# A change to a kernel

A Trainium2 kernel in raw Bass. Each change is traced through the code before it is run; then its result is given, and at the end why.

## The inputs

The reference program's inputs, by name, type and shape:

~~~text
x: float32 [2, 256, 512]
ctx_4096: float32 [2, 512, 512]
L0_attn_Wq: float32 [512, 512]
L0_attn_Wk: float32 [512, 128]
L0_attn_Wv: float32 [512, 128]
L0_attn_Wo: float32 [512, 512]
L0_xattn_Wq: float32 [512, 512]
L0_xattn_bq: float32 [512]
L0_xattn_Wk: float32 [512, 512]
L0_xattn_bk: float32 [512]
L0_ffn_w_gate: float32 [1376, 512]
L0_ffn_w_up: float32 [1376, 512]
L0_ffn_w_down: float32 [512, 1376]
~~~

## The kernel

This version passes the check below. Parts that the changes do not touch are left out, as marked.

~~~python
from contextlib import ExitStack
import numpy as np
import concourse.bass as bass
from concourse import mybir
F32 = mybir.dt.float32
F32R = mybir.dt.float32r
F16 = mybir.dt.float16
BF16 = mybir.dt.bfloat16
ALU = mybir.AluOpType
ACT = mybir.ActivationFunctionType
AX = mybir.AxisListType
P = 128
B, T, D = 2, 256, 512
TT = B * T // P
KD = D // P
HEADS, KV, DH = 32, 8, 16
GROUP = HEADS // KV
NG = B * KV
CTX = 512
PT = CTX // P
INNER = 1376
IT = 11
# ... lines 23 to 29 stand in the diff
INTER_SCALE = 1.0 / 16
def inner_rows(it):
    return P if it < IT - 1 else LAST
def decoder_layer(nc, x_d, ctx_d, ctxT_d, wqkv_d, wo_d, xwq_d, xwk_d, bq_d, bk_d,
                  gate_d, up_d, down_d, ident_d, mask_d, rope_d, out_d):
    stack = ExitStack()
    with stack:
        def sb(name, shape, dt=F32, where=stack):
            return where.enter_context(nc.sbuf_tensor(name, shape, dt))
# ... lines 39 to 43 left out
        def sem(name):
            return stack.enter_context(nc.semaphore(name))
        x = sb("x", [P, TT, D])
        xn = sb("xn", [P, 2, D])
# ... lines 48 to 64 left out
        wo, wo_r = sb_twice("wo", [P, KD, D])
        xwq, xwq_r = sb_twice("xwq", [P, KD, D])
# ... lines 67 to 84 left out
        wqkv_lo0 = sb("wqkv_lo0", [P, QKV], F32R, places)
        places.close()
        ctx_cols = sb("ctx_cols", [P, KD, T])
# ... lines 88 to 94 stand in the diff
        vaug = sb("vaug", [P, TT, KV, 2 * DH])
        stat = sb("stat", [P, 2, 6])
# ... lines 97 to 103 stand in the diff
        neground = sb("neground", [P, 1])
        mx = sb("mx", [P, 2, 2, 2, 2])
        mT = sb("mT", [2 * GROUP, 2, P], F32R)
        oT = sb("oT", [P, 2, T])
        rden = sb("rden", [P, 2, 2, GROUP])
        part = sb("part", [P, 3, 5])
# ... lines 110 to 124 left out
        raw = sb("raw", [P, IT * D], F32, raw_scope)
# ... lines 126 to 134 left out
        ks = sb("ks", [P, B, KV, T], F32R, early)
# ... lines 136 to 164 left out
        wqkv_lo1 = sb("wqkv_lo1", [P, QKV], F32R, places)
        places.close()
        ctx_tok[1] = sb("ctx_tok1", [P, 2, D])
# ... lines 168 to 173 stand in the diff
        wqkv_in = [sem(f"wqkv_in{k}") for k in range(KD)]
        const_in, xw_in, wo_in, raw_in = (
            sem("const_in"), sem("xw_in"), sem("wo_in"), sem("raw_in"))
        ones_placed, k_low_copied = sem("ones_placed"), sem("k_low_copied")
        k_placed, q_placed = [sem(f"k_placed{b}") for b in range(B)], [
            [sem(f"q_placed{b}{t}") for t in range(2)] for b in range(B)]
        ctxT_in, ctx_in = [sem(f"ctxT_in{b}") for b in range(B)], [sem(f"ctx_in{b}") for b in range(B)]
# ... lines 181 to 190 stand in the diff
        tab_ps, tab_sb, w_high, w_low = sem("tab_ps"), sem("tab_sb"), sem("w_high"), sem("w_low")
        qkv_ps, rope_read, roped_ready = sem("qkv_ps"), sem("rope_read"), sem("roped_ready")
        hi_ready, lo_ready = sem("hi_ready"), sem("lo_ready")
        vT_sb, v_ps, v_sb = sem("vT_sb"), sem("v_ps"), sem("v_sb")
        side_full = [sem(f"side_full{s}") for s in range(4)]
        side_read = [sem(f"side_read{s}") for s in range(4)]
        column_ps, column_read = sem("column_ps"), sem("column_read")
        split_hi, split_lo, evacuated_hi = sem("split_hi"), sem("split_lo"), sem("evacuated_hi")
        smax_ps, max_done, mT_ps, m_sb = sem("smax_ps"), sem("max_done"), sem("mT_ps"), sem("m_sb")
        sT_ps, exp_done, causal_done = sem("sT_ps"), sem("exp_done"), sem("causal_done")
        pv_ps, pv_sb, oT_ps, norm_done = sem("pv_ps"), sem("pv_sb"), sem("oT_ps"), sem("norm_done")
# ... lines 202 to 243 left out
        def wait_whole(eng, w, c):
            if (w, c) in POOL_CHUNKS:
                eng.wait_ge(pool_whole, POOL_CHUNKS.index((w, c)) + 1)
# ... lines 247 to 282 stand in the diff
                 ("g", 1, 1), ("low", "ctx", 0), ("ffn", 4), ("high", "ctx", 2), ("high", "ctx", 3),
                 ("xs", 2), ("low", "ctx", 1), ("low", "ctx", 2), ("xs", 3), ("low", "ctx", 3), ("xpT", 2),
# ... lines 285 to 292 stand in the diff
            return ps[:, bank_of, T:T + 1]
        def column_no(piece):
            return [COLUMN_AT[n] for n in COLUMNS].index(piece) + 1
        def beside(it, slot):
            return BESIDE[it][slot]
        in_bank = ("u", "a", "c", "cc", "wo", "xT", "g", "xs", "xpT", "xo")
        SIDE_BANKS = (6, 7, 1, 0)
        side_at, used = {}, [0] * len(SIDE_BANKS)
# ... lines 301 to 311 left out
        def side_bank(*piece):
            return ps[:, SIDE_BANKS[side_at[piece][0]], :]
        def wait_side(eng, *piece):
            s, n = side_at[piece]
            eng.wait_ge(side_full[s], n + 1)
        def wait_side_read(eng, *piece):
# ... lines 318 to 323 stand in the diff
        def wait_split(eng, name):
            eng.wait_ge(split_lo, 1 + max(n for n, s in enumerate(SPLITS) if s[0] == name))
        def low_part(name):
            return split[name][2]
        def side_done(*piece):
            return side_read[side_at[piece][0]]
        def whole(eng, unit, w, c):
# ... lines 331 to 339 left out
        def _(sp):
            def load_x(t):
                b, q = divmod(t, 2)
                sp.dma_start(x[:, t, :], x_d[b, q * P:(q + 1) * P, :]).then_inc(x_in[t], 16)
            for t in range(TT):
                load_x(t)
                if t == 1:
                    sp.dma_start(ident[:, :], ident_d).then_inc(ident_in, 16)
            for k in range(KD):
# ... lines 349 to 361 stand in the diff
                    if not high:
                        sp.wait_ge(k_low_copied, b + 1)
                    for c in copies:
                        for o in range(2):
                            src = (roped_hi if high else roped_lo)[:, 0, o, b * T:(b + 1) * T]
                            sp.dma_start(ks[2 * c + o:P:8, b, :, :].bitcast(F32), src.bitcast(F32)
                                         ).then_inc(k_placed[b], 16)
            def scatter_q(pair, b, o):
                if o == 0 and pair == 1:
                    sp.wait_ge(q_zeroed[b], 1)
                for high, copies in ((True, (0, 1)), (False, (2,))):
                    sp.wait_ge(hi_ready if high else lo_ready, 2 * pair + o + (3 if high else 1))
# ... lines 374 to 394 left out
            for i in range(NG):
# ... lines 396 to 398 left out
                if i == 6:
                    for b in range(B):
                        for t in range(2):
                            sp.wait_ge(q_placed[b][t], 16 * 6)
                    sp.dma_start(wo[:, :, :], wo_d.rearrange("(k p) n -> p k n", p=P)).then_inc(wo_in, 16)
                if i == CTX_LOAD:
                    sp.wait_ge(sT_ps, KV)
                    load_context(0)
# ... lines 407 to 413 stand in the diff
                        lo = k * INNER // D
                        hi = min((k + 1) * INNER // D, IT - 1)
                        sp.dma_start(raw[:, lo * D:hi * D].rearrange("p (k n) -> p k n", k=hi - lo),
                                     down_d[lo * P:hi * P, :].rearrange("(k p) n -> p k n", p=P)
                                     ).then_inc(raw_in, 16)
                        if k == KD - 1:
                            sp.dma_start(raw[0:LAST, (IT - 1) * D:IT * D], down_d[(IT - 1) * P:INNER, :]
                                         ).then_inc(raw_in, 16)
            sp.wait_ge(sT_ps, NG)
            load_context(1)
            for t in range(TT):
                b, q = divmod(t, 2)
                sp.wait_ge(out_ready, t + 1)
                sp.dma_start(out_d[b, q * P:(q + 1) * P, :], x[:, t, :]).then_inc(out_stored, 16)
            sp.wait_ge(out_stored, 16 * TT)
        @block.gpsimd
        def _(pool):
            nc.gpsimd.memset(neghalf[:, :], -0.5).then_inc(consts_set, 1)
            nc.gpsimd.memset(ones[:, :], 1.0).then_inc(consts_set, 1)
            nc.gpsimd.memset(vaug[:, :, :, DH:2 * DH], 1.0).then_inc(consts_set, 1)
            pool.wait_ge(consts_set, 3)
            def root(n):
# ... lines 436 to 445 stand in the diff
            pool.wait_ge(const_in, 16 * 4)
            for c in range(2):
                for z in range(2):
                    nc.gpsimd.tensor_copy(angles[:, c, :, z, :, :], rope[:, :, c, 8 * c:8 * c + 8].unsqueeze(
                        3).broadcast_to([P, 2, 8, 8])).then_inc(angles_set, 1)
            root(2)
            root(3)
            for n in range(3 * KD):
                kind, k = divmod(n, KD)
                pool.wait_ge(w_high, n + 1)
                for to, w, high in zip(packed(kind, low_weights(k)), loaded(kind, wqkv[:, k, :]), packed(kind, wqkv_hi[:, k, :])):
                    ins = nc.gpsimd.tensor_tensor(to, w, high.bitcast(F32), ALU.subtract)
                ins.then_inc(w_low, 1)
            pool.wait_ge(const_in, 16 * 4)
            pool.wait_ge(ident_in, 16)
            nc.gpsimd.tensor_copy(identb[:, :], ident[:, :]).then_inc(bkbc_set, 1)
# ... lines 462 to 469 stand in the diff
                        whole(pool, nc.gpsimd, *piece[1:])
                    if piece[0] in ("wo", "xo"):
                        root(norm_no(1 if piece[0] == "wo" else 2, piece[1]))
            for it in range(NG + 4):
                i = it - 2
                if 0 <= i < NG:
# ... lines 476 to 486 left out
        def _(act):
            act.dma_start(rope[:, :, :, :], rope_d).then_inc(const_in, 16)
            act.dma_start(maskf[:, :], mask_d).then_inc(const_in, 16)
            act.dma_start(bqk[:, 0, :], bq_d).then_inc(const_in, 16)
            act.dma_start(bqk[:, 1, :], bk_d).then_inc(const_in, 16)
            def tile_T(t):
# ... lines 493 to 503 stand in the diff
                for to, w in zip(packed(kind, wqkv_hi[:, k, :]), loaded(kind, wqkv[:, k, :])):
                    ins = nc.scalar.copy(to, w)
                ins.then_inc(w_high, 1)
            def high_keys(b):
                cols = slice(b * T, (b + 1) * T)
                act.wait_ge(roped_ready, 2 * b + 2)
                for to in (slice(0, 64), slice(64, P)):
                    nc.scalar.copy(roped_hi[to, 0, :, cols], turned[0:64, 0, :, cols]).then_inc(hi_ready, 1)
            def copy_low_keys(b):
                cols = slice(b * T, (b + 1) * T)
# ... lines 514 to 520 left out
            def high_roped(pair, o):
                act.wait_ge(roped_ready, 2 * pair + o + 3)
                if pair == 2:
                    for b in range(B):
                        act.wait_ge(k_placed[b], 16 * 6)
# ... lines 526 to 533 stand in the diff
                nc.scalar.activation(to, raw[0:rows, at:at + n], ACT.Abs,
                                     accum_out=part[0:rows, w, c:c + 1]).then_inc(abs_done, 1)
            def ternary(w, c):
# ... lines 537 to 540 left out
                nc.scalar.activation(tern_target(w)[0:rows, at:at + n], raw[0:rows, at:at + n], ACT.Sign,
                                     bias=neground[0:rows, :]).then_inc(tern_ready, 1)
            def xattn_prob(t):
# ... lines 544 to 546 left out
                nc.scalar.activation(xprob[:, t % 2, :], side_bank("xs", t), ACT.Exp, bias=xnb[:, t:t + 1],
                                     scale=D ** -0.5, accum_out=xsum[:, t:t + 1]).then_inc(side_done("xs", t), 1)
# ... lines 549 to 555 left out
            def ffn_high(n):
# ... lines 557 to 560 left out
                nc.scalar.copy(in_hi[0:r, n % 3, :], inter[0:r, n % 2, :]).then_inc(in_hi_ready, 1)
            def side(pieces):
                for piece in pieces:
                    kind, arg = piece[0], piece[1:]
                    if kind == "high":
                        name, k = arg
# ... lines 567 to 573 stand in the diff
                    if kind in ("a", "cc", "g", "xpT"):
                        wait_side(act, *piece)
                    if kind == "a":
                        m, half = arg
                        nc.scalar.copy(amat[:, m, half * T:(half + 1) * T], side_bank(*piece)[:, 0:T]
# ... lines 579 to 586 stand in the diff
                        ternary(*arg)
                    elif piece in EVACUATED:
                        if kind == "cc":
# ... lines 590 to 615 left out
                    elif kind == "g":
                        b, half = arg
# ... lines 618 to 625 left out
                    elif kind == "xpT":
                        t = arg[0]
                        nc.scalar.copy(xprobT[:, t % 2, :, :], side_bank(*piece).rearrange("p (k q) -> p k q", k=PT)
                                       ).then_inc(side_done(*piece), 1)
                    elif kind == "ffn":
# ... lines 631 to 633 left out
            act.wait_ge(consts_set, 3)
            nc.scalar.mul(neground[:, :], neghalf[:, :], 2.0 * ROUND).then_inc(neground_set, 1)
# ... lines 636 to 652 stand in the diff
            high_weights(2, 0)
            high_weights(2, 1)
# ... lines 655 to 693 left out
        def _(dve):
# ... lines 695 to 701 left out
            def stats(n):
                s = n % 4
                link(nc.vector.bn_stats(stat[:, n % 2, :], x[:, tile_of(n), :]))
                link(nc.vector.bn_aggr(mv[:, s, :], stat[:, n % 2, :]))
                if n >= TT:
                    dve.wait_ge(rstd_ready, n - 1)
                nc.vector.tensor_scalar(veps[:, s:s + 1], mv[:, s, 1:2], EPS, None, ALU.add).then_inc(var_ready, 1)
# ... lines 709 to 715 stand in the diff
                dve.wait_ge(xnT_high, t + 1)
                cols = slice(t * P, (t + 1) * P)
                nc.vector.tensor_tensor(xnT_lo[:, :, cols], bank(t).rearrange("p (k q) -> p k q", k=KD),
                                        xnT_hi[:, :, cols].bitcast(F32), ALU.subtract).then_inc(xnT_low, 1)
            def turn(src, to, to_sin, rows, blocks):
                for c, out in ((0, to), (1, to_sin)):
                    nc.vector.tensor_tensor(out, src, tab[0:rows, c, :].unsqueeze(1).broadcast_to([rows, blocks, T]),
                                            ALU.mult).then_inc(rope_read, 1)
            def rotate_keys(b):
                dve.wait_ge(qkv_ps, b + 1)
                dve.wait_ge(tab_sb, 1)
                cols = slice(b * T, (b + 1) * T)
# ... lines 728 to 733 left out
            def low_keys(b):
                cols = slice(b * T, (b + 1) * T)
# ... lines 736 to 738 left out
            def rotate(pair):
# ... lines 740 to 750 left out
                nc.vector.tensor_tensor(cos[:, 1, :], cos[:, 1, :], sin[:, 0, :], ALU.add).then_inc(roped_ready, 1)
            def low_roped(pair):
                s = pair % 2
                for o in range(2):
                    dve.wait_ge(hi_ready, 2 * pair + o + 3)
                    if pair == 2 and o == 0:
                        for b in range(B):
# ... lines 758 to 776 stand in the diff
            low_keys(1)
            rotate(1)
# ... lines 779 to 781 left out
            nc.vector.tensor_tensor_reduce(stat[:, 0, 0:KD], bqk[:, 0, :], bqk[:, 1, :], 1.0, 0.0,
                                           ALU.mult, ALU.add, dotp[:, :]).then_inc(dot_ready, 1)
# ... lines 784 to 787 left out
                nc.vector.tensor_scalar(scl[:, w:w + 1], column(("sum", w)), 1.0 / (D * INNER), None,
                                        ALU.mult).then_inc(column_read, 1)
# ... lines 790 to 795 left out
            def add_self(t):
                wait_side(dve, "wo", t)
                nc.vector.tensor_tensor(x[:, t, :], x[:, t, :], side_bank("wo", t), ALU.add
                                        ).then_inc(side_done("wo", t), 1)
                wait_side_read(dve, "wo", t)
                stats(norm_no(1, t))
            def before(layer, t):
                n = norm_no(layer, t) - 2
                if n >= TT:
                    wait_side(dve, "xT", 1 + (n - TT) % 4 // 2, tile_of(n))
                else:
# ... lines 807 to 813 stand in the diff
                    wait_side(dve, "xpT", t - 2)
                link(nc.vector.tensor_tensor_reduce(xprob[:, t % 2, :], xn[:, norm_no(1, t) % 2, :], ubc[:, :], 1.0,
                                                    0.0, ALU.mult, ALU.add, xr[:, t:t + 1]))
                link(nc.vector.tensor_tensor(xr[:, t:t + 1], xr[:, t:t + 1], cvec[:, KD:KD + 1], ALU.add))
            def x_bias(t):
                c = slice(t, t + 1)
                wait_side(dve, "xs", t)
                link(nc.vector.tensor_reduce(xmx[:, c], side_bank("xs", t), AX.X, ALU.max))
                link(nc.vector.tensor_tensor(xmx[:, c], xmx[:, c], xr[:, c], ALU.add))
                link(nc.vector.tensor_tensor(xnb[:, c], xr[:, c], xmx[:, c], ALU.subtract))
                nc.vector.tensor_scalar(xnb[:, c], xnb[:, c], D ** -0.5, None, ALU.mult).then_inc(xnb_ready, 1)
# ... lines 825 to 828 left out
                nc.vector.scalar_tensor_tensor(out=x[:, t, :], in0=side_bank("xo", t), scalar=xrs[:, t:t + 1],
                                               in1=x[:, t, :], op0=ALU.mult, op1=ALU.add
                                               ).then_inc(side_done("xo", t), 1)
# ... lines 832 to 839 left out
            def ffn(n):
# ... lines 841 to 880 left out
            def take_column(piece):
                dve.wait_ge(column_ps, column_no(piece))
                if piece[0] == "dot":
                    nc.vector.tensor_copy(cvec[:, KD:KD + 1], column(piece)).then_inc(column_read, 1)
                    return
                scale_of(piece[1])
                if piece[1] == 2:
                    link(nc.vector.tensor_tensor(out_scale[:, 0:1], scl[:, 0:1], scl[:, 1:2], ALU.mult))
                    link(nc.vector.tensor_scalar(out_scale[:, 1:2], out_scale[:, 0:1], scl[:, 2:3],
                                                 1.0 / INTER_SCALE, ALU.mult, ALU.mult))
            def side(pieces):
                for piece in pieces:
                    kind, arg = piece[0], piece[1:]
                    if kind == "low":
                        name, k = arg
                        dve.wait_ge(split_hi, SPLITS.index(arg) + 1)
                        whole_chunk = split[name][0][:, k, :]
                        nc.vector.tensor_tensor(low_part(name)[:, k, :], whole_chunk,
                                                split[name][1][:, k, :].bitcast(F32), ALU.subtract
                                                ).then_inc(split_lo, 1)
                    elif piece in EVACUATED:
                        low_parts(piece)
                    elif kind == "c":
                        wait_side(dve, *piece)
                        row = crow[:, :, :]
                        nc.vector.tensor_tensor(row, side_bank(*piece)[:, 0:KD * 32].rearrange("p (k r) -> p k r", k=KD),
                                                fold[:, :].unsqueeze(1).broadcast_to([P, KD, 32]),
                                                ALU.mult).then_inc(side_done(*piece), 1)
                        wait_side_read(dve, *piece)
                        nc.vector.tensor_reduce(cvec[:, 0:KD], row, AX.X, ALU.add).then_inc(c_ready, 1)
                    elif kind == "part":
                        sum_parts(*arg)
                    elif kind == "whole":
                        whole(dve, nc.vector, *arg)
                    elif kind == "wo":
                        add_self(*arg)
                    elif kind == "n2":
                        cross_input(*arg)
                    elif kind == "xs":
                        x_bias(*arg)
                    elif kind == "xo":
                        add_cross(*arg)
                    elif kind == "n3":
                        normalise(norm_no(2, arg[0]), lambda: before(2, arg[0]))
                    elif kind == "hl":
                        h_low(arg[0])
                    elif kind == "ffn":
                        ffn(*arg)
            dve.wait_ge(consts_set, 3)
            for it in range(NG + 4):
                i = it - 4
                if 0 <= i < NG:
# ... lines 933 to 936 left out
                    for q in range(2):
                        nc.vector.tensor_tensor(
# ... lines 939 to 941 left out
                            ALU.mult).then_inc(norm_done, 1)
                i = it
                if i < NG:
# ... lines 945 to 947 left out
                    nc.vector.tensor_reduce(mx[:, i % 2, :, :, 0], bank(2).rearrange("p (z h k) -> p z h k", z=2, h=2),
                                            AX.X, ALU.max).then_inc(max_done, 1)
                    nc.vector.tensor_reduce(mx[:, i % 2, :, :, 1],
# ... lines 951 to 966 stand in the diff
            def transpose_tile(to, src):
                for k in range(KD):
# ... lines 969 to 978 stand in the diff
                for c in range(2):
                    for q in range(2):
                        at = slice(c * T + q * P, c * T + (q + 1) * P)
                        mm = nc.tensor.transpose(ps[:, 6, at], angles[:, c, q, :, :, :].rearrange(
                            "p z d s -> p (z d s)"), ident[:, :])
                mm.then_inc(tab_ps, 1)
            def keys_high(b):
                cols = slice(b * T, (b + 1) * T)
# ... lines 987 to 995 left out
            def keys_low(b):
                cols = slice(b * T, (b + 1) * T)
                for k in range(KD):
                    pe.wait_ge(w_low, k + 1)
                    for o in range(2):
                        mm = nc.tensor.matmul(ps[:, 4 + b, o * T:(o + 1) * T],
# ... lines 1002 to 1004 left out
            def project(pair):
# ... lines 1006 to 1010 left out
                for o in range(2):
                    out = bank(PAIR_BANK[pair] + o)
                    cols = slice((2 * pair + o) * P, (2 * pair + o + 1) * P)
# ... lines 1014 to 1018 left out
                    for k in range(KD):
                        pe.wait_ge(w_low, KD * pair + k + 1)
                        mm = nc.tensor.matmul(out, low_weights(k)[:, cols], xnT_hi[:, k, :], start=False,
                                              stop=(k == KD - 1))
                    mm.then_inc(qkv_ps, 1)
            def values_T():
                pe.wait_ge(vT_sb, 2)
                for t in range(TT):
                    for half in range(2):
                        mm = nc.tensor.transpose(ps[:, 3, t * P + 64 * half:t * P + 64 * half + 64],
                                                 vT[64:P, t // 2, half, t % 2 * P:(t % 2 + 1) * P],
                                                 ident[64:P, 64:P])
                mm.then_inc(v_ps, 1)
            def three_passes(to, left, left_lo, right, right_lo):
                for k in range(KD):
                    for n, (lhs, rhs) in enumerate(((left, right), (left, right_lo), (left_lo, right))):
# ... lines 1035 to 1060 stand in the diff
                                mm = nc.tensor.matmul(
                                    to[32 * j:32 * j + 32, 0:KD * 32].rearrange("p (m r) -> p m r", m=KD),
                                    bqbc[:, k, 0:32],
                                    xwk[:, k, :].rearrange("p (m j r) -> p j m r", m=KD, r=32)[:, j],
                                    start=(k == 0), stop=(k == KD - 1), tile_position=(0, 32 * j))
                    elif kind == "cc":
                        t = arg[0]
                        pe.wait_ge(norm_done, 2 * KV * (t // 2 + 1))
                        mm = transpose_tile(to, ctx_tok[t // 2][:, t % 2, :])
                    elif kind == "wo":
# ... lines 1071 to 1073 left out
                        cols = slice(t % 2 * P, (t % 2 + 1) * P)
                        if t >= 2:
                            wait_split(pe, "wo")
                            mm = three_passes(to, lambda k: ctx_cols1[0][:, k, cols],
                                              lambda k: ctx_cols1[1][:, k, cols],
                                              lambda k: split["wo"][1][:, k, :], lambda k: low_part("wo")[:, k, :])
                        for k in range(KD if t < 2 else 0):
                            mm = nc.tensor.matmul(to, ctx_cols[:, k, cols], wo[:, k, :],
                                                  start=(k == 0), stop=(k == KD - 1))
                    elif kind == "xT":
                        n = norm_no(*arg)
                        pe.wait_ge(xn_ready, xn_count(n))
                        mm = transpose_tile(to, xn[:, n % 2, :])
                    elif kind == "g":
                        b, half = arg
# ... lines 1089 to 1093 left out
                        for j in range(2):
                            m = 2 * half + j
                            for k in range(KD):
                                mm = nc.tensor.matmul(to[:, j * T:(j + 1) * T], amat[:, k, m * P:(m + 1) * P],
                                                      xnT[:, k, b * T:(b + 1) * T],
                                                      start=(k == 0), stop=(k == KD - 1))
                    elif kind == "xs":
# ... lines 1101 to 1105 left out
                        cols = slice(t % 2 * P, (t % 2 + 1) * P)
                        if b == 1:
                            wait_split(pe, "ctxT")
                            mm = three_passes(to, lambda k: gT1_hi[:, k, cols], lambda k: gT1_lo[:, k, cols],
# ... lines 1110 to 1137 left out
            def ffn_up(n):
                b, it = divmod(n, IT)
                r = inner_rows(it)
                cols = slice(it * P, it * P + r)
# ... lines 1142 to 1152 left out
                for w, where, ready in ((gate_q, 0, gate_ps), (up_q, 2, up_ps)):
                    if n >= 2 and where == 2:
                        pe.wait_ge(inter_ready, n - 1)
                    for k in range(KD):
                        for h in (h_hi, h_lo):
                            mm = nc.tensor.matmul(ps[0:r, where + n % 2, 0:T], w[:, k, cols],
# ... lines 1159 to 1161 left out
            def ffn_down(n):
# ... lines 1163 to 1169 left out
                for q in range(2):
                    for half in (in_hi, in_lo):
                        mm = nc.tensor.matmul(bank(4 + q), half[0:r, n % 3, q * P:(q + 1) * P],
# ... lines 1173 to 1175 left out
                    mm.then_inc(down_ps, 1)
            pe.wait_ge(consts_set, 2)
            def keep_busy(n):
                for _ in range(n):
                    nc.tensor.matmul(bank(7, P), ones[:, :], ones[:, :], start=True, stop=True)
            for _ in range(WARM_UP):
                nc.tensor.matmul(bank(7), ones[:, :], ones[:, :].unsqueeze(1).broadcast_to([P, 4, P]),
# ... lines 1183 to 1195 stand in the diff
            keys_low(1)
            project(1)
            values_T()
# ... lines 1199 to 1201 left out
            def scores_by_query(i):
# ... lines 1203 to 1222 left out
                def late(z, h):
                    nc.tensor.matmul(ps[:, z, h * T:(h + 1) * T], qs[rows[z], b, s + h, P:T],
                                     ks[rows[z], b, g, :], start=False, stop=True, skip_group_check=True)
                nc.tensor.matmul(bank(2).rearrange("p (h k) -> p h k", h=4), identb[:, :],
                                 tri.broadcast_to([P, 4, P]), start=True, stop=False, skip_group_check=True)
                mask_late(1)
                early(0, 0)
# ... lines 1230 to 1237 stand in the diff
                pe.wait_ge(first_rows, i + 1)
                early(1, 0)
                early(1, 1).then_inc(smax_ps, 1)
            def maxima_T(i):
                pe.wait_ge(max_done, 2 * (i + 1))
                nc.tensor.transpose(ps[0:2 * GROUP, 0, 0:P], mx[:, i % 2, :, :, :].rearrange("p z h q -> p (z h q)"),
                                    ident[:, :]).then_inc(mT_ps, 1)
# ... lines 1245 to 1273 left out
            def weighted_values(i):
# ... lines 1275 to 1286 left out
                for h in range(GROUP):
                    j = h % 2 * 2 + h // 2
                    mm = nc.tensor.matmul(ps[32 * h:32 * h + 32, 7, P:T], vaug[:, 2 * b + 1, g, :],
                                          prob[:, i % 2, 4 * T + j * P:4 * T + (j + 1) * P], start=False,
                                          stop=True, tile_position=(0, 32 * h))
                mm.then_inc(pv_ps, 1)
            def output_T(i):
                pe.wait_ge(pv_sb, i + 1)
                for q in range(2):
# ... lines 1296 to 1308 stand in the diff
                side_products(beside(it, 1))
# ... lines 1310 to 1322 stand in the diff
    import concourse.bacc as _bacc
    from concourse.bass_utils import run_bass_kernel_spmd as _run
    a = {k: np.asarray(v) for k, v in inputs.items()}
# ... lines 1326 to 1349 left out
~~~

## The check

Each version is built for the chip and then run in the instruction-level simulator with its race detector on. The run must end, and the outputs must be finite and agree with the reference within bounds. A version can fail by a data race, a semaphore race, a deadlock, NaN or inf, wrong values, a read of memory that it has not written, or a refusal by the build. The simulator fills memory that was never written with NaN and refuses most reads of bytes that still belong to an earlier tile.

## Change 1, to the kernel above

~~~diff
--- before.py
+++ after.py
@@ -23,7 +23,7 @@
 LAST = INNER - (IT - 1) * P
 QK = (HEADS + KV) * DH
 QKV = QK + KV * DH
-WARM_UP = 3
+WARM_UP = 4
 MASKED = -1.0e30
 EPS = 1e-5
 ROUND = 1.5 * 2.0 ** 23
@@ -88,7 +88,6 @@
         crow = sb("crow", [P, KD, 32])
         ubc = sb("ubc", [P, D])
         bqk = sb("bqk", [P, 2, KD])
-        bkbc = sb("bkbc", [P, KD, P])
         bqbc = sb("bqbc", [P, KD, 32])
         dotp = sb("dotp", [P, 1])
         cvec = sb("cvec", [P, KD + 1])
@@ -97,7 +96,6 @@
         mv = sb("mv", [P, 4, 2])
         veps = sb("veps", [P, 4])
         rstd = sb("rstd", [P, 4])
-        shift = sb("shift", [P, 4])
         neghalf = sb("neghalf", [P, 1])
         ones = sb("ones", [P, P])
         fold = sb("fold", [P, 32])
@@ -168,6 +166,7 @@
         gT0 = sb("gT0", [P, KD, T])
         xprob = sb("xprob", [P, 2, CTX])
         xprobT = sb("xprobT", [P, 2, PT, P])
+        bkq, bkq_term = xprob[:, 0, :], xprob[:, 1, :]
         ps = stack.enter_context(nc.psum_tensor("ps", [P, 8, D], F32))
         x_in = [sem(f"x_in{t}") for t in range(TT)]
         ident_in = sem("ident_in")
@@ -181,10 +180,11 @@
         m_placed = [sem("m_placed0"), sem("m_placed1")]
         out_stored = sem("out_stored")
         consts_set, bkbc_set, k_zeroed = sem("consts_set"), sem("bkbc_set"), sem("k_zeroed")
+        bkq_set = sem("bkq_set")
+        up_in = [sem(f"up_in{k}") for k in range(KD)]
         q_zeroed = [sem("q_zeroed0"), sem("q_zeroed1")]
         dot_ready, c_ready, neground_set = sem("dot_ready"), sem("c_ready"), sem("neground_set")
         var_ready, rstd_ready, xn_ready = sem("var_ready"), sem("rstd_ready"), sem("xn_ready")
-        shift_ready, xn_act = sem("shift_ready"), sem("xn_act")
         first_rows, second_rows = sem("first_rows"), sem("second_rows")
         xnT_ps, xnT_high, xnT_low = sem("xnT_ps"), sem("xnT_high"), sem("xnT_low")
         angles_set = sem("angles_set")
@@ -247,36 +247,36 @@
             else:
                 eng.wait_ge(dve_whole, DVE_CHUNKS.index((w, c)) + 1)
         def xn_count(n):
-            return n + 1 if n < 2 else n - 1
+            return n + 1
         def norm_no(layer, t):
             return t if layer == 0 else TT + 4 * (t // 2) + 2 * (layer - 1) + t % 2
         BEFORE = [("a", 0, 0), ("a", 0, 1)]
         BESIDE = [
-            ([("part", 0)], [], [("u", 0)]),
-            ([("whole", 0, 0), ("whole", 0, 1)], [("whole", 0, 2), ("whole", 0, 3)], [("tern", 0, 0), ("u", 1)]),
-            ([], [], [("tern", 0, 1), ("a", 1, 0)]),
-            ([], [], [("tern", 0, 2), ("a", 1, 1)]),
-            ([], [], [("tern", 0, 3), ("a", 2, 0)]),
-            ([], [], [("c",)]),
-            ([], [], [("a", 2, 1)]),
-            ([], [], [("abs", 1, 0), ("a", 3, 0)]),
-            ([], [], [("abs", 1, 1), ("a", 3, 1)]),
-            ([], [("abs", 1, 2)], [("abs", 1, 3)]),
-            ([("part", 1)], [], []),
-            ([("whole", 1, 0), ("whole", 1, 1)], [("cc", 0)], [("tern", 1, 0), ("whole", 1, 2), ("whole", 1, 3)]),
-            ([("cc", 1)], [], [("tern", 1, 1), ("wo", 0), ("tern", 1, 2)]),
-            ([("wo", 1)], [], [("tern", 1, 3), ("n2", 0)]),
-            ([("xT", 1, 0), ("n2", 1)], [("xT", 1, 1)], [("high", "wo", 0)]),
-            ([("g", 0, 0), ("low", "wo", 0), ("high", "wo", 1)], [],
-             [("g", 0, 1), ("low", "wo", 1), ("high", "wo", 2), ("low", "wo", 2), ("high", "wo", 3), ("low", "wo", 3)]),
-            ([("xs", 0), ("abs", 2, 0)], [("abs", 2, 1)], [("xs", 1), ("abs", 2, 2)]),
-            ([("xpT", 0), ("abs", 2, 3)], [("abs", 2, 4)], [("xpT", 1), ("xo", 0)]),
-            ([("part", 2), ("n3", 0), ("xo", 1)], [], [("xT", 2, 0)]),
-            ([("n3", 1), ("hl", 0), ("whole", 2, 0), ("tern", 2, 0)], [("cc", 2)],
-             [("xT", 2, 1), ("hl", 1), ("whole", 2, 1), ("whole", 2, 2), ("tern", 2, 1), ("whole", 2, 3),
-              ("whole", 2, 4), ("tern", 2, 2)]),
+            ([], [], [("a1", 1, 0)]),
+            ([("part", 0)], [], [("a", 1, 0)]),
+            ([("whole", 0, 0), ("whole", 0, 1)], [], [("tern", 0, 0), ("u",), ("whole", 0, 2), ("whole", 0, 3)]),
+            ([], [], [("a1", 1, 1), ("tern", 0, 1)]),
+            ([], [], [("a", 1, 1), ("tern", 0, 2)]),
+            ([], [], [("a", 2, 0), ("tern", 0, 3)]),
+            ([], [], [("a1", 2, 1)]),
+            ([], [], [("a", 2, 1), ("abs", 1, 0)]),
+            ([], [], [("a1", 3, 0), ("abs", 1, 1)]),
+            ([], [], [("a", 3, 0), ("abs", 1, 2)]),
+            ([], [("c",)], [("a", 3, 1), ("abs", 1, 3)]),
+            ([("cc", 0), ("part", 1)], [("cc", 1)], [("wo", 0)]),
+            ([("whole", 1, 0), ("whole", 1, 1)], [],
+             [("tern", 1, 0), ("wo", 1), ("n2", 0), ("whole", 1, 2), ("whole", 1, 3)]),
+            ([("xT", 1, 0)], [("n2", 1)], [("xT", 1, 1), ("tern", 1, 1), ("high", "wo", 0)]),
+            ([("g", 0, 0)], [], [("tern", 1, 2), ("g", 0, 1), ("low", "wo", 0), ("high", "wo", 1)]),
+            ([("xs", 0)], [], [("xs", 1), ("tern", 1, 3), ("low", "wo", 1), ("high", "wo", 2)]),
+            ([("low", "wo", 2)], [("xpT", 0)], [("xo", 0), ("xpT", 1), ("abs", 2, 0), ("abs", 2, 1)]),
+            ([("high", "wo", 3), ("n3", 0)], [("xo", 1), ("low", "wo", 3)], [("abs", 2, 2)]),
+            ([("xT", 2, 0)], [("n3", 1)], [("hl", 0), ("abs", 2, 3), ("abs", 2, 4), ("part", 2)]),
+            ([("xT", 2, 1)], [("cc", 2)],
+             [("hl", 1), ("cc", 3), ("whole", 2, 0), ("tern", 2, 0), ("whole", 2, 1), ("whole", 2, 2), ("tern", 2, 1),
+              ("whole", 2, 3), ("whole", 2, 4), ("tern", 2, 2)]),
         ]
-        AFTER = [("cc", 3), ("tern", 2, 3), ("wo", 2), ("tern", 2, 4), ("ffn", 0), ("n2", 2), ("wo", 3), ("ffn", 1),
+        AFTER = [("wo", 2), ("tern", 2, 3), ("tern", 2, 4), ("ffn", 0), ("n2", 2), ("wo", 3), ("ffn", 1),
                  ("xT", 1, 2), ("n2", 3), ("ffn", 2), ("high", "ctxT", 0), ("xT", 1, 3), ("high", "ctxT", 1),
                  ("low", "ctxT", 0), ("ffn", 3), ("low", "ctxT", 1), ("high", "ctxT", 2), ("high", "ctxT", 3),
                  ("g", 1, 0), ("low", "ctxT", 2), ("low", "ctxT", 3), ("high", "ctx", 0), ("high", "ctx", 1),
@@ -285,8 +285,8 @@
                  ("ffn", 5), ("xpT", 3), ("xo", 2), ("ffn", 6),
                  ("n3", 2), ("xo", 3), ("xT", 2, 2), ("hl", 2), ("ffn", 7), ("ffn", 8), ("n3", 3), ("ffn", 9),
                  ("xT", 2, 3), ("hl", 3)] + [("ffn", n) for n in range(10, 2 * IT + 2)]
-        COLUMN_AT = {0: ("sum", 0), 5: ("dot",), 10: ("sum", 1), 18: ("sum", 2)}
-        UP_LOADS, CTX_LOAD, DOWN_LOADS = {3: (0, 1), 5: (2, 3)}, 9, {12: (0, 1), 13: (2, 3)}
+        COLUMN_AT = {1: ("sum", 0), 6: ("dot",), 11: ("sum", 1), 18: ("sum", 2)}
+        UP_LOADS, CTX_LOAD, DOWN_LOADS = {3: (0, 1), 5: (2, 3)}, 9, {13: (0, 1), 15: (2, 3)}
         COLUMNS = sorted(COLUMN_AT)
         def column(piece):
             bank_of = 2 if piece == ("sum", 2) else 0
@@ -318,6 +318,7 @@
             s, n = side_at[piece]
             eng.wait_ge(side_read[s], n + 1)
         split = {"wo": (wo, xwq_r, wo_r), "ctxT": (ctxT[1], ctxT1_hi, ctxT1_r), "ctx": (ctx_n[1], ctx1_hi, ctx_n1_r)}
+        HALVED = [p for step in BESIDE for slot in step for p in slot if p[0] == "a1"]
         SPLITS = [p[1:] for p in [q for step in BESIDE for slot in step for q in slot] + AFTER if p[0] == "high"]
         EVACUATED = [p for p in [q for step in BESIDE for slot in step for q in slot] + AFTER
                      if p in (("cc", 2), ("cc", 3), ("g", 1, 0), ("g", 1, 1), ("xpT", 2), ("xpT", 3))]
@@ -349,13 +350,13 @@
                 sp.dma_start(wqkv[:, k, :], wqkv_d[k * P:(k + 1) * P, :]).then_inc(wqkv_in[k], 16)
             sp.dma_start(xwq[:, :, :], xwq_d.rearrange("(k p) n -> p k n", p=P)).then_inc(xw_in, 16)
             sp.dma_start(xwk[:, :, :], xwk_d.rearrange("(k p) n -> p k n", p=P)).then_inc(xw_in, 16)
+            raw_k = raw[:, 0:KD * INNER].rearrange("p (k n) -> p k n", k=KD)
+            sp.dma_start(raw_k, gate_d.rearrange("(k p) n -> p k n", p=P)).then_inc(raw_in, 16)
             sp.wait_ge(consts_set, 2)
-            sp.wait_ge(k_zeroed, 1)
+            sp.wait_ge(k_zeroed, 2)
             for z in range(2):
                 sp.dma_start(ks[64 * z + 6:64 * z + 7, :, :, :].bitcast(F32), ones[0:B * KV * T // P, :]
                              ).then_inc(ones_placed, 16)
-            raw_k = raw[:, 0:KD * INNER].rearrange("p (k n) -> p k n", k=KD)
-            sp.dma_start(raw_k, gate_d.rearrange("(k p) n -> p k n", p=P)).then_inc(raw_in, 16)
             def scatter_k(b):
                 for high, copies in ((True, (0, 2)), (False, (1,))):
                     sp.wait_ge(hi_ready if high else lo_ready, 2 * b + 2 if high else b + 1)
@@ -407,7 +408,7 @@
                 if i in UP_LOADS:
                     for k in UP_LOADS[i]:
                         sp.wait_ge(tern_ready, k + 1)
-                        sp.dma_start(raw_k[:, k, :], up_d[k * P:(k + 1) * P, :]).then_inc(raw_in, 16)
+                        sp.dma_start(raw_k[:, k, :], up_d[k * P:(k + 1) * P, :]).then_inc(up_in[k], 16)
                 if i in DOWN_LOADS:
                     for k in DOWN_LOADS[i]:
                         sp.wait_ge(tern_ready, CH[1] + k + 1)
@@ -436,10 +437,6 @@
                 pool.wait_ge(var_ready, n + 1)
                 s = slice(n % 4, n % 4 + 1)
                 nc.gpsimd.tensor_tensor(rstd[:, s], veps[:, s], neghalf[:, :], ALU.pow).then_inc(rstd_ready, 1)
-                if 2 <= n < TT:
-                    pool.wait_ge(rstd_ready, n + 1)
-                    nc.gpsimd.tensor_scalar(shift[:, s], mv[:, n, 0:1], rstd[:, s], -1.0, ALU.mult, ALU.mult
-                                            ).then_inc(shift_ready, 1)
             nc.gpsimd.memset(qs[:, 1, :, :].rearrange("p s q -> p (s q)").bitcast(F32), 0.0).then_inc(q_zeroed[1], 1)
             root(0)
             root(1)
@@ -462,8 +459,15 @@
             nc.gpsimd.tensor_copy(maskb[:, :], maskf[:, :]).then_inc(bkbc_set, 1)
             nc.gpsimd.tensor_copy(bqbc[:, :, :], bqk[:, 0, :].unsqueeze(2).broadcast_to([P, KD, 32])
                                   ).then_inc(bkbc_set, 1)
-            nc.gpsimd.tensor_copy(bkbc[:, :, :], bqk[:, 1, :].unsqueeze(2).broadcast_to([P, KD, P])
-                                  ).then_inc(bkbc_set, 1)
+            pool.wait_ge(xw_in, 32)
+            pool.wait_ge(w_low, 3 * KD)
+            nc.gpsimd.tensor_scalar(bkq, xwq[:, 0, :], bqk[:, 1, 0:1], None, ALU.mult).then_inc(bkq_set, 1)
+            for k in range(1, KD):
+                nc.gpsimd.tensor_scalar(bkq_term, xwq[:, k, :], bqk[:, 1, k:k + 1], None, ALU.mult
+                                        ).then_inc(bkq_set, 1)
+                pool.wait_ge(bkq_set, 2 * k)
+                nc.gpsimd.tensor_tensor(bkq, bkq, bkq_term, ALU.add).then_inc(bkq_set, 1)
+                pool.wait_ge(bkq_set, 2 * k + 1)
             def side(pieces):
                 for piece in pieces:
                     if piece[0] == "whole":
@@ -493,11 +497,6 @@
                 act.wait_ge(xnT_ps, t + 1)
                 nc.scalar.copy(xnT_hi[:, :, t * P:(t + 1) * P],
                                bank(t).rearrange("p (k q) -> p k q", k=KD)).then_inc(xnT_high, 1)
-            def normalise(t):
-                act.wait_ge(shift_ready, t - 1)
-                act.wait_ge(xnT_ps, t - 1)
-                nc.scalar.activation(xn[:, t % 2, :], x[:, t, :], ACT.Identity, bias=shift[:, t:t + 1],
-                                     scale=rstd[:, t:t + 1]).then_inc(xn_act, 1)
             def high_weights(kind, k):
                 if kind == 0:
                     act.wait_ge(wqkv_in[k], 16)
@@ -526,8 +525,10 @@
                 nc.scalar.copy(roped_hi[:, pair % 2, o, :], turned[:, pair % 2, o, :]).then_inc(hi_ready, 1)
             def sum_abs(w, c):
                 rows, at, n = chunks(w)[c]
-                if c == 0:
-                    act.wait_ge(raw_in, 16 * [1, 1 + KD, 2 + 2 * KD][w])
+                if w == 1:
+                    act.wait_ge(up_in[c], 16)
+                elif c == 0:
+                    act.wait_ge(raw_in, 16 * [1, 0, 2 + KD][w])
                 if w == 0 and c > 0:
                     act.wait_ge(abs_done, c)
                 to = up_q[:, KD - 1, :] if w == 0 else tern_target(w)[0:rows, at:at + n]
@@ -567,7 +568,7 @@
                         if name == "wo":
                             wait_side(act, "wo", 1)
                             wait_side(act, "a", KD - 1, 1)
-                            wait_side(act, "u", 1)
+                            wait_side(act, "u")
                         else:
                             act.wait_ge(ctxT_in[1] if name == "ctxT" else ctx_in[1], 16)
                         nc.scalar.copy(split[name][1][:, k, :], split[name][0][:, k, :]).then_inc(split_hi, 1)
@@ -579,8 +580,7 @@
                                        ).then_inc(side_done(*piece), 1)
                     elif kind == "u":
                         wait_side(act, *piece)
-                        cols = slice(arg[0] * T, (arg[0] + 1) * T)
-                        nc.scalar.copy(ubc[:, cols], side_bank(*piece)[:, 0:T]).then_inc(side_done(*piece), 1)
+                        nc.scalar.copy(ubc[:, :], side_bank(*piece)).then_inc(side_done(*piece), 1)
                     elif kind == "abs":
                         sum_abs(*arg)
                     elif kind == "tern":
@@ -636,17 +636,13 @@
             nc.scalar.mul(qs[:, 0, :, :].rearrange("p s q -> p (s q)"),
                           ones[:, 0:1].broadcast_to([P, HEADS // 2 * T]), 0.0).then_inc(q_zeroed[0], 1)
             tile_T(0)
-            high_weights(0, 0)
-            normalise(2)
             tile_T(1)
-            high_weights(0, 1)
-            normalise(3)
-            high_weights(0, 2)
+            for k in range(KD):
+                high_weights(0, k)
             tile_T(2)
-            high_weights(0, 3)
+            tile_T(3)
             act.wait_ge(tab_ps, 1)
             nc.scalar.copy(tab[:, :, :], bank(6).rearrange("p (c q) -> p c q", c=2)).then_inc(tab_sb, 1)
-            tile_T(3)
             for k in range(KD):
                 high_weights(1, k)
             high_keys(0)
@@ -709,7 +705,8 @@
             def normalise(n, transposed):
                 s = n % 4
                 dve.wait_ge(rstd_ready, n + 1)
-                transposed()
+                if transposed:
+                    transposed()
                 nc.vector.tensor_scalar(xn[:, n % 2, :], x[:, tile_of(n), :], mv[:, s, 0:1], rstd[:, s:s + 1],
                                         ALU.subtract, ALU.mult).then_inc(xn_ready, 1)
             def low_tile(t):
@@ -758,19 +755,26 @@
                             dve.wait_ge(k_placed[b], 16 * 6)
                     nc.vector.tensor_tensor(roped_lo[:, s, o, :], turned[:, s, o, :],
                                             roped_hi[:, s, o, :].bitcast(F32), ALU.subtract).then_inc(lo_ready, 1)
-            nc.vector.memset(ks[:, :, :, :].rearrange("p b g q -> p (b g q)").bitcast(F32), 0.0).then_inc(k_zeroed, 1)
+            def zero_keys(b):
+                nc.vector.memset(ks[:, b, :, :].rearrange("p g q -> p (g q)").bitcast(F32), 0.0).then_inc(k_zeroed, 1)
+            zero_keys(0)
             link(nc.vector.memset(part[:, :, :], 0.0))
             def start(t):
                 dve.wait_ge(x_in[t], 16)
                 stats(t)
             start(0)
             start(1)
-            normalise(0, lambda: None)
+            normalise(0, None)
+            normalise(1, None)
             start(2)
-            normalise(1, lambda: None)
+            low_tile(0)
             start(3)
-            for t in range(TT):
-                low_tile(t)
+            low_tile(1)
+            normalise(2, lambda: dve.wait_ge(xnT_ps, 1))
+            normalise(3, lambda: dve.wait_ge(xnT_ps, 2))
+            zero_keys(1)
+            low_tile(2)
+            low_tile(3)
             rotate_keys(0)
             low_keys(0)
             rotate_keys(1)
@@ -807,7 +811,7 @@
                     dve.wait_ge(xnT_ps, n + 1)
             def cross_input(t):
                 normalise(norm_no(1, t), lambda: before(1, t))
-                wait_side_read(dve, "u", 1)
+                wait_side_read(dve, "u")
                 dve.wait_ge(column_read, column_no(("dot",)))
                 dve.wait_ge(xn_ready, xn_count(norm_no(1, t)))
                 if t >= 2:
@@ -951,16 +955,21 @@
                                             ps[:, 0:2, :].rearrange("p z (h k) -> p z h k", h=2),
                                             AX.X, ALU.max).then_inc(max_done, 1)
                 side(beside(it, 0))
-                side(beside(it, 1) + beside(it, 2))
-                if it in COLUMN_AT:
-                    take_column(COLUMN_AT[it])
+                side(beside(it, 1))
                 i = it
                 if i < NG:
                     dve.wait_ge(mT_ps, i + 1)
+                    if it in COLUMN_AT:
+                        dve.wait_ge(column_ps, column_no(COLUMN_AT[it]))
                     if i >= 2:
                         dve.wait_ge(m_placed[i % 2], 32 * (i // 2))
                     nc.vector.tensor_scalar(mT[:, i % 2, :], ps[0:2 * GROUP, 0, 0:P], -1.0, None, ALU.mult
                                             ).then_inc(m_sb, 1)
+                if it in COLUMN_AT and it < NG:
+                    take_column(COLUMN_AT[it])
+                side(beside(it, 2))
+                if it in COLUMN_AT and it >= NG:
+                    take_column(COLUMN_AT[it])
             side(AFTER)
         @block.tensor
         def _(pe):
@@ -969,10 +978,7 @@
                     mm = nc.tensor.transpose(to[:, k * P:(k + 1) * P], src[:, k * P:(k + 1) * P], ident[:, :])
                 return mm
             def tile_T(t):
-                if t < 2:
-                    pe.wait_ge(xn_ready, t + 1)
-                else:
-                    pe.wait_ge(xn_act, t - 1)
+                pe.wait_ge(xn_ready, t + 1)
                 transpose_tile(bank(t), xn[:, t % 2, :]).then_inc(xnT_ps, 1)
             def tables_T():
                 pe.wait_ge(angles_set, 4)
@@ -1035,26 +1041,32 @@
                         mm = nc.tensor.matmul(to, lhs(k), rhs(k), start=(k == 0 and n == 0),
                                               stop=(k == KD - 1 and n == 2))
                 return mm
+            def wait_side_free(*piece):
+                s, n = side_at[piece]
+                if n >= 1:
+                    pe.wait_ge(side_read[s], n)
             def side_products(pieces):
                 for piece in pieces:
                     kind, arg = piece[0], piece[1:]
                     if piece in side_at:
-                        s, n = side_at[piece]
+                        s = side_at[piece][0]
                         to = side_bank(*piece)
-                        if n >= 1:
-                            pe.wait_ge(side_read[s], n)
+                        wait_side_free(*piece)
                     if kind in ("u", "a", "c"):
                         pe.wait_ge(xw_in, 32)
-                    if kind == "a":
+                    if kind == "a1":
+                        to = side_bank("a", *arg)
+                        wait_side_free("a", *arg)
+                    if kind in ("a", "a1"):
                         m, half = arg
-                        for k in range(KD):
+                        halved = ("a1", m, half) in HALVED
+                        for k in range(KD // 2 if halved and kind == "a" else 0, KD // 2 if kind == "a1" else KD):
                             mm = nc.tensor.matmul(to[:, 0:T], xwq[:, k, m * P:(m + 1) * P],
                                                   xwk[:, k, half * T:(half + 1) * T],
                                                   start=(k == 0), stop=(k == KD - 1))
                     elif kind == "u":
-                        for k in range(KD):
-                            mm = nc.tensor.matmul(to[:, 0:T], bkbc[:, k, :], xwq[:, k, arg[0] * T:(arg[0] + 1) * T],
-                                                  start=(k == 0), stop=(k == KD - 1))
+                        pe.wait_ge(bkq_set, 2 * KD - 1)
+                        mm = nc.tensor.matmul(to, ones[:, :], bkq, start=True, stop=True)
                     elif kind == "c":
                         for k in range(KD):
                             for j in range(P // 32):
@@ -1183,13 +1195,12 @@
                                  start=True, stop=True)
             pe.wait_ge(ident_in, 16)
             tile_T(0)
-            keep_busy(4)
+            keep_busy(1)
             tile_T(1)
-            keep_busy(4)
-            tile_T(2)
             tables_T()
             keep_busy(2)
             keys_high(0)
+            tile_T(2)
             tile_T(3)
             keys_low(0)
             keys_high(1)
@@ -1230,8 +1241,12 @@
                 late(1, 0)
                 early(0, 1).then_inc(first_rows, 1)
                 late(1, 1)
+                if i >= 4:
+                    output_T(i - 4)
                 if i >= 1:
                     pe.wait_ge(m_sb, i)
+                if i - 1 in COLUMN_AT:
+                    pe.wait_ge(column_read, column_no(COLUMN_AT[i - 1]))
                 mask_late(0)
                 late(0, 0)
                 late(0, 1)
@@ -1296,13 +1311,13 @@
                     mm = nc.tensor.transpose(ps[:, 7, T + q * P:T + (q + 1) * P], oT[:, i % 2, q * P:(q + 1) * P],
                                              ident[:, :])
                 mm.then_inc(oT_ps, 1)
-            pe.wait_ge(bkbc_set, 4)
+            pe.wait_ge(bkbc_set, 3)
             pe.wait_ge(consts_set, 3)
             for it in range(NG + 4):
-                if 0 <= it - 4 < NG:
-                    output_T(it - 4)
                 if it < NG:
                     scores_by_query(it)
+                elif it - 4 < NG:
+                    output_T(it - 4)
                 side_products(beside(it, 0))
                 if 0 <= it - 2 < NG:
                     scores_by_key(it - 2)
@@ -1310,13 +1325,10 @@
                 if 0 <= it - 3 < NG:
                     weighted_values(it - 3)
                 side_products(beside(it, 2))
+                if it < NG:
+                    maxima_T(it)
                 if it in COLUMN_AT:
-                    pe.wait_ge(max_done, 2 * min(it + 1, NG))
                     column_sum(COLUMN_AT[it])
-                if it < NG:
-                    if it in COLUMN_AT:
-                        pe.wait_ge(column_read, column_no(COLUMN_AT[it]))
-                    maxima_T(it)
             pe.wait_ge(norm_done, 2 * NG)
             side_products(AFTER)
 def kernel(**inputs):
~~~

### Trace

1. Hunks in order.
 - `WARM_UP` goes from 3 to 4. `bkbc` and `shift` go.
 - `bkq` and `bkq_term` become views of `xprob`. `bkq_set` and `up_in[k]` are new; `shift_ready` and `xn_act` go.
 - `xn_count` becomes n+1. `BESIDE`, `AFTER`, `COLUMN_AT` and `DOWN_LOADS` are rescheduled, with "a1" half products.
 - SP: the gate load moves earlier, `k_zeroed` is awaited at 2, and up loads use `up_in`.
 - Pool: the shift goes and the `bkq` sum is added.
 - ACT: `normalise` goes, tile order changes, and "u" is evacuated as 512 columns.
 - DVE: it normalises four tiles, zeroes `ks` in two memsets, and runs slot 2 and the column after `mT`.
 - PE: "a1", one "u" matmul, `output_T` inside `scores_by_query`, and `column_sum` after `maxima_T`.

2. Start-up: is an `xn` slot overwritten while PE reads it? DVE runs `normalise(0)`, `normalise(1)`, then `normalise(2, lambda: dve.wait_ge(xnT_ps, 1))`. Slot 0 is rewritten only after PE's first transpose completes, and slot 1 after the second. PE `tile_T(2)` waits `xn_ready` 3. Later norms 4 to 7 come in the order n2 0, n2 1, n3 0, n3 1, so n+1 counts them. Norm 4 waits `xnT_ps` 3.

3. Start-up cycle? PE does tile 0, tile 1, tables, keys_high(0), tile 2, tile 3. Keys of batch 0 need weights (ACT copies all four after tile 1) and tiles 0 and 1. DVE runs `low_tile(0)` and `low_tile(1)` before `normalise(2)`. Pool's `root(2)` needs `var_ready` 3, from `start(2)`, which precedes `low_tile(0)`. ACT's tiles 2 and 3 wait on PE, which by then needs only earlier ACT work. The table copy still precedes `high_weights(1, k)`. No loop appears. Lines 987 to 995 are left out.

4. Removed shift: Pool's self-wait on `rstd_ready` served only `shift`. DVE still waits `rstd_ready` n+1 before reading `rstd`.

5. `ks`: both memsets increment `k_zeroed`, and SP waits 2 before the ones rows. Scatters follow on the same issuing queue, so that wait covers them. The gate load loses the `consts_set` and `k_zeroed` waits. Those order memsets of other names, and the reader waits `raw_in` 16. What could share the bytes of `raw` is not printed.

6. `raw_in` counts: gate 1, down KD+1 = 5, total 6 = 2+KD, matching `[1, 0, 2 + KD][w]`. Up chunk c waits `up_in[c]` 16. Loads at i=3 need `tern_ready` 2 (tern 0,1 at step 3), and at i=5 need 4 (step 5). Down loads at 13 need 6 (tern 1,1 at 13), and at 15 need 8 (tern 1,3 at 15). Each is met in its own step, while the scores of that step need the maxima placed two steps earlier. No cycle.

7. `bkq`: first product makes 1. For k=1 the term makes 2, wait 2, add makes 3, wait 3. k=2 ends at 5 and k=3 at 7 = `2 * KD - 1`, PE's wait. The Trainium skill says consecutive Pool instructions need a semaphore wait where cores share data; here each dependent pair has a wait anyway. Operands are SBUF fp32 with a [P,1] scalar. `bqk` was awaited through `const_in` and `xwq` through `xw_in` 32.

8. Whose bytes are under `xprob`? It is allocated after `places.close()`, so an early buffer may lie there. `pool.wait_ge(w_low, 3 * KD)` orders Pool's reads of `wqkv`, and through `w_high` ACT's reads. `wqkv_lo1` is 768*4 = 3072 bytes, and `ctx_tok1` alone takes 4096. Full placement is left out, so a PE read of a low weight there can be neither shown nor excluded.

9. Later writes of `xprob`: `cross_input` waits `wait_side_read(dve, "u")`. That follows ACT's copy, which follows PE's read of `bkq`. `xwq` is overwritten by "high wo" only after `wait_side(act, "u")` and the last "a". The "u" result is the ones matrix times the sum over k of bk·xwq: the same row in every partition, 512 fp32, one bank.

10. "a1": at step 0 k=0,1 run with `start` at k=0; at step 1 k=2,3 finish with `stop`. Between each half and its partner (steps 0/1, 3/4, 6/7, 8/9) no other piece with a bank comes in the list. So nothing among the side pieces clears the bits by a new start. Repeating `wait_side_free` is harmless. An "a1" is not in `in_bank`, so it gets no own slot in `side_at`, and no printed evacuation branch matches it. Whether the tail of `side_products` guards its increment by `side_at` is left out.

11. Column in bank 0: can PE and DVE collide? At step 1 PE runs `maxima_T(1)`, then `column_sum`. DVE waits `mT_ps` 2 and `column_ps` 1 before reading bank 0 for `mT`, then takes the column. PE at i=2 waits `m_sb` 2 and `column_read` 1 before `mask_late(0)`. The earlier `early` products appear to go to bank 2, whose tri mask spans four blocks, and the printed z=1 `late` products go to bank 1. Steps 6 and 11 follow the same pattern. At 18 the column is in bank 2, and `maxima_T(15)` already waited `max_done` 32.

12. DVE slot 2 now follows `mT`: does PE need a slot-2 DVE read before `maxima_T`? Step 11 has one "wo", step 12 one "wo", step 15 one "xs". The preceding bank user is read in an earlier step or slot (`x_bias(0)` is in slot 0 of step 15). Step 13 needs `xn` from n2 1, in slot 1. Step 10 "c" is in slot 1. The two-piece case, xo 0 then xpT 1 at step 16, is past NG and has no `mT`. No deadlock.

13. `output_T(i-4)` inside the scores: DVE normalises that group before waiting `smax_ps`, and PE issues the transpose before `smax_ps`. Its wait `pv_sb` concerns the previous step's values. cc 0 at 11 needs 16 of `norm_done`: group 7, normalised at step 11. cc 2 and cc 3 at 19 need 32: group 15, at step 19. Both are satisfied beforehand.

14. `part` 2 at step 18 comes after abs 2,4 in the same slot, before PE's column. `take_column` for it≥NG follows slot 2. Splits wo 0 to 3 keep their order on ACT and DVE. `bkbc_set` now has exactly three increments for PE's wait of 3. Space shrinks.

15. Weighing: every printed wait closes. The riskiest new access is Pool's write of `bkq` over reused bytes, covered by `pool.wait_ge(w_low, 3 * KD)` as far as the printed lines go. A race there through unseen placement is the leading alternative, followed by a deadlock. A pass is expected.

Verdict before the run: it passes the check (chance of passing: 77 in 100).

### Result

The version passed the check. It also gave the right result on a Trainium2 chip.

## Why change 1 passed

A near version deadlocked:

~~~text
DeadlockException: Deadlock detected!
simulate(): machine quiescent with 25 timeline(s) still parked — deadlock:
  core 0 I-1239: parked on SemWait { wait: SyncWait { sync_type: semaphore, id: 174, ant_name: Some("evacuated_hi"), wait_mode: sem_ge_imm, wait_value: Some(1), wait_reg: None }, receive_overhead_ns: 7 }
  core 0 I-205: parked on SemWait { wait: SyncWait { sync_type: semaphore, id: 202, ant_name: Some("out_ready"), wait_mode: sem_ge_imm, wait_value: Some(1), wait_reg: None }, receive_overhead_ns: 0 }
[cut]
~~~

From that version to this one:

~~~diff
--- before.py
+++ after.py
@@ -271,9 +271,9 @@
             ([("xs", 0)], [], [("xs", 1), ("tern", 1, 3), ("low", "wo", 1), ("high", "wo", 2)]),
             ([("low", "wo", 2)], [("xpT", 0)], [("xo", 0), ("xpT", 1), ("abs", 2, 0), ("abs", 2, 1)]),
-            ([("high", "wo", 3), ("n3", 0)], [("xo", 1), ("low", "wo", 3)], [("abs", 2, 2), ("xT", 2, 0)]),
-            ([("n3", 1)], [], [("cc", 2), ("hl", 0), ("abs", 2, 3), ("abs", 2, 4), ("xT", 2, 1), ("part", 2)]),
-            ([("hl", 1)], [("cc", 3)],
-             [("whole", 2, 0), ("tern", 2, 0), ("whole", 2, 1), ("whole", 2, 2), ("tern", 2, 1), ("whole", 2, 3),
-              ("whole", 2, 4), ("tern", 2, 2)]),
+            ([("high", "wo", 3), ("n3", 0)], [("xo", 1), ("low", "wo", 3)], [("abs", 2, 2)]),
+            ([("xT", 2, 0)], [("n3", 1)], [("hl", 0), ("abs", 2, 3), ("abs", 2, 4), ("part", 2)]),
+            ([("xT", 2, 1)], [("cc", 2)],
+             [("hl", 1), ("cc", 3), ("whole", 2, 0), ("tern", 2, 0), ("whole", 2, 1), ("whole", 2, 2), ("tern", 2, 1),
+              ("whole", 2, 3), ("whole", 2, 4), ("tern", 2, 2)]),
         ]
         AFTER = [("wo", 2), ("tern", 2, 3), ("tern", 2, 4), ("ffn", 0), ("n2", 2), ("wo", 3), ("ffn", 1),
~~~

The place most easily broken is where `("cc", 2)` stands in `BESIDE`. The rule is in the code: PE runs `pe.wait_ge(norm_done, 2 * KV * (t // 2 + 1))`, which for t=2 is 32. DVE adds two increments per group. In its step `it` it normalises group `it - 4` before any side piece, so group 15 is normalised at step 19 and only then is 32 reached. Here `("cc", 2)` sits in slot 1 of step 19 and `("cc", 3)` in slot 2, after the increments.

The near version had `("cc", 2)` in slot 2 of step 18, where `norm_done` reaches at most 30. PE would stop there. `("cc", 2)` is in `EVACUATED`, so ACT's high part waits for PE, and DVE in the same slot runs `low_parts(piece)`, whose lines are left out but which appears to wait for ACT. Even past that, `take_column` of step 18 waits on `column_ps`, and PE runs `column_sum` only after the piece. DVE then never reaches group 15. The message fits: the wait on `evacuated_hi` for 1 is likely DVE's for this piece, and the wait on `out_ready` for 1 is SP's output loop, downstream of the stall. PE's own wait is not among the lines shown.

The kernel before the change also had `("cc", 2)` at step 19. The near version on a chip: not run; the unmet wait is in the program itself. The passing version gave the right result on a chip.

The trace in hindsight. The forecast was right, and step 13 decided it: "cc 2 and cc 3 at 19 need 32: group 15, at step 19" is exactly what the near version violated. Recounted: 2*8*1 = 16 for cc 0, 2*8*2 = 32 for cc 2 and cc 3.

The `bkq_set` total of 7, the `raw_in` total of 6, the 3072 and 4096 bytes and the `max_done` value of 32 all recount.

Steps 3, 5, 8 and 10 rested partly on left-out lines, as did step 6 on the value of `CH[1]` and step 11 on the bank used by `early`. The pass settles for the check the doubts over the bytes under `xprob`, the earlier gate load and the "a1" halves.

To carry over. When a side piece is moved to another step of a hand-written schedule, compute the semaphore value it waits for and check that the engine producing it gets there before that engine itself waits on the piece's result.
